# A change to a kernel

A Trainium2 kernel in raw Bass. Each change is traced through the code before it is run; then its result is given, and at the end why.

## The inputs

From the reference program:

~~~python
kernel_name = 'mk_sandwich_d1_jaxref_r4_2019e7'
~~~

The reference program's inputs, by name, type and shape:

~~~text
L0_attn_x: float32 [4, 1024, 512]
L0_attn_w_qkv: float32 [1536, 512]
L0_attn_b_qkv: float32 [1536]
L0_attn_w_out: float32 [512, 512]
L0_attn_b_out: float32 [512]
L0_ffn_router_weight: float32 [8, 512]
L0_ffn_gate_up_proj: float32 [8, 704, 512]
L0_ffn_down_proj: float32 [8, 512, 352]
L0_ffn_sh_gate_w: float32 [1408, 512]
L0_ffn_sh_up_w: float32 [1408, 512]
L0_ffn_sh_down_w: float32 [512, 1408]
L0_ffn_shared_gate_w: float32 [1, 512]
~~~

## The kernel

This version passes the check below. Parts that the changes do not touch are left out, as marked.

~~~python
import itertools
import math
from contextlib import ExitStack
import numpy as np
import concourse.bass as bass
from concourse import mybir
ALU = mybir.AluOpType
ACT = mybir.ActivationFunctionType
F32 = mybir.dt.float32
F32R = mybir.dt.float32r
I32 = mybir.dt.int32
AX = mybir.AxisListType
P = 128
D = 512
KT = D // P
HEADS, HD = 16, 32
GH = P // HD
G = HEADS // GH
TOK = 512
NC = TOK // P
NB = 8
SEQ = 1024
NCH = NB * NC
E, I_MOE, I_SH = 8, 352, 1408
NT = I_SH // P
NF = NB * NT
R = E + 1
EPS = 1e-5
RSQRT_GUESS = float(0x5F3759DF)
UNIT = 768
WGU, WDN = 2, 3
RAW = 3
NW = 16
WAS = 4
WAR = 2 * KT
RWW = (KT - 1) * R + P
GT = 256
NG = (2 * NB * TOK + E * (GT - 1)) // GT
SUB = GT // P
NJ = NG * SUB
NZ = NG // 3
ZROWS = NJ * P // NZ
GU = 2 * I_MOE
DT = 3
DROWS = (P, P, I_MOE - 2 * P)
XG = 8
FW = 16
LEAD = 8
FINALS_FROM = 4
DX = D + 2
NY = 4
BEFORE = 7
INTERLEAVED = 62
PERIOD, FILL_FROM = 44, 60
F_MOE = BEFORE * NT
PLACES = {
# ... lines 57 to 59 left out
    "N1": (3.45, 4, 5.45, 6.45,),
    "T1": (5.2, 6.53, 7.2, 8.2,),
    "wa": (7.18, 7.36, 7.54, 7.72, 10.45, 10.01, 12.45, 13.45, 14.45, 15.45, 16.45, 17.3, 23.15, 23.3, 23.45, 23.6,),
    "QK": (10, 11, 12, 13.15, 14, 15, 16, 16.71,),
    "xr": (24, 24.3, 44.45, 44.67,),
    "Z": (16.22, 18.45, 20.6, 21.3, 25.39, 26.39, 28.54, 28.94, 33.94, 33.63, 36.79, 37.49, 42.17, 43.65, 45.1, 45.87,),
    "KT": (18, 27.12, 35.35, 42.87,),
    "S": (19, 20, 22, 23.75, 27.39, 27.94, 30.85, 30.94, 35.49, 36.49, 38.49, 39.49, 43.87, 44.87, 46.87, 47.87,),
    "V": (21.15, 21.85, 23.3, 23.85,),
    "IP": (21.6, 24.6, 29.39, 31.94, 37.79, 40.49, 46.32, 48.87,),
    "ST": (25, 32.94, 41.49, 49.87,),
    "OUT": (28.27, 35.39, 43.94, 50.87,),
    "LO": (36.6, 51,),
    "LN": (37.6, 53.57,),
    "L": (38.45, 53.52,),
    "LX": (39.23, 54.8,),
    "x1o": (41.23, 39.67, 54.3, 52.1,),
    "T2": (41.6, 42.6, 56, 56.74,),
    "xto": (58.7,),
    "R1": (57.21,),
    "R2": (58.88,),
    "SM1": (59.42,),
    "SM2": (60.46,),
    "SM3": (61.11,),
    "SM4": (61.47,),
    "CM": (63.97,),
    "RK": (64.43,),
    "sc": (61.09,),
    "PG": (66.45,),
# ... lines 89 to 91 left out
OPENING = {
# ... lines 93 to 109 left out
ARGS = {"Z": (NC, G), "S": (NC, G), "IP": (NC, 2)}
def attention_offsets(a):
    s = []
    for kind, places in PLACES.items():
        if a == 0:
            places = OPENING.get(kind, places)
        shape = ARGS.get(kind, (len(places),) if len(places) > 1 else ())
        for args, at in zip(itertools.product(*(range(n) for n in shape)), places):
            s.append((at, (kind, a, *args)))
    if a == 0:
        for i in range(NZ):
            s.append((20 + 8 * (i // G) + i % G, ("zf", a, i)))
    return s
# ... lines 123 to 142 left out
def ffn_last(n):
    return [("HH", n), ("HL", n)] + ffn_down(n)
def ffn_down(n):
    f, t = divmod(n, NT)
    out = [("DN", n)]
    if t == NT - 1:
        for c in range(NC):
            out += [("EV", f, c), ("sho", f, c)]
    return out
# ... lines 152 to 155 left out
    def split(kind, n):
        if g + 1 < NG and live:
            out.append((kind, g + 1, n))
# ... lines 159 to 170 left out
        out += [("GU", j, 2), ("GU", j, 3), ("MS", j)]
    if j:
        out += [("MD", j - 1), ("yo", j - 1)]
        if j - 1 + XG < NJ:
            out += [("xg", j - 1 + XG)]
    for n in ((2, 3) if s == 0 else (1, 2)):
        split("WG" if s == 0 else "WD", n)
    if live:
        if s == 0 and g + 3 < NG:
            out += [("rgu", g + 3)]
        if s == 1 and g + 2 < NG:
            out += [("rdn", g + 2)]
    return out
def final_chunk(q):
    return [("FX", q), ("fo", q)]
PASSES = {"T1": 2, "QK": 12, "V": 12, "KT": 2, "S": 4, "IP": 6, "ST": 4, "OUT": 12, "T2": 2, "R1": 12, "R2": 2, "RK": 1,
          "GA": 12, "UP": 12, "DN": 12}
def passes(pieces):
    return sum(PASSES.get(p[0], 0) for p in pieces)
def schedule():
    seq = []
    placed = sorted(((PERIOD * a + at, piece) for a in range(NB) for at, piece in attention_offsets(a)),
                    key=lambda x: x[0])
    parts = [p for n in range(INTERLEAVED) for p in ffn_parts(n)]
    total = sum(max(1, passes([p])) for at, p in placed if at >= FILL_FROM) + sum(passes(p) for p in parts)
    given, filled = 0, 0
    for at, piece in placed:
        if at >= FILL_FROM:
            if not given:
                seq += [("raw", u) for u in range(RAW)]
                for half in range(2):
# ... lines 202 to 254 left out
PIECES = schedule()
PARTS = {"N1A": "V", "N1B": "V", "N1": "A", "W": "AV", "T1": "PAV", "QK": "PA", "V": "PV", "KT": "PV", "Z": "A", "S": "PV",
         "IP": "PAV", "ST": "PV", "OUT": "PV", "LO": "V", "LN": "A", "L": "V", "LX": "A", "T2": "PAV", "R1": "PA", "R2": "PV",
         "SM1": "AV", "SM2": "V", "SM3": "V", "SM4": "V", "CM": "V", "RK": "PV", "PG": "V",
         "SPL": "AV", "GA": "P", "UP": "P", "SI": "AV", "HH": "A", "HL": "V", "DN": "P", "EV": "A",
         "WG": "AV", "WD": "AV", "GU": "P", "HT": "PAV", "XT": "PAV", "MS": "AV", "MD": "PA",
# ... lines 261 to 263 left out
ORDER = {e: [p for p in PIECES if e in PARTS[p[0]]] for e in "PAVSG"}
PLACE = {e: {p: i + 1 for i, p in enumerate(ORDER[e])} for e in "PAV"}
BANKED = [p for p in ORDER["P"] if p[0] in
          ("T1", "QK", "V", "KT", "S", "IP", "ST", "OUT", "T2", "R1", "R2", "RK")]
ALONE = sum(p in BANKED for p in ORDER["P"][:ORDER["P"].index(("GA", 0))])
BANK = {p: i % 8 if i < ALONE else 6 + i % 2 for i, p in enumerate(BANKED)}
def bank_before(piece):
    i = BANKED.index(piece)
    return next((p for p in reversed(BANKED[:i]) if BANK[p] == BANK[piece]), None)
def last_alone(bank):
    return next(p for p in reversed(BANKED[:ALONE]) if BANK[p] == bank)
def done(engine, *piece):
    return PLACE[engine][piece]
R_THR = 0
R_LE = R_THR + 16
R_GIDX = R_LE + E * E
R_PCOL = R_GIDX + NG
R_TRI = R_PCOL + 1
R_W = R_TRI + P
def build(nc, x, w_att, w_ffn, w_gu, w_dn, w_router, b_qk, b_v, b_out, t_mask, t_dq, t_dk, t_lam, t_blk, t_ident,
          t_rank, t_newton, t_route, t_ids, out):
    x_d = x.rearrange("(b c p) d -> b c p d", b=NB, c=NC)
    out_d = out.rearrange("(n p) d -> n p d", p=P)
    xt_d = nc.dram_tensor("xt_scratch", [NB, 2, P, KT * TOK], F32, kind="Internal").ap()
    acc_d = nc.dram_tensor("ffn_out", [NB * TOK + GT, D], F32, kind="Internal").ap()
    ws_d = nc.dram_tensor("att_w_split", [NW, 2, P, D], F32, kind="Internal").ap()
    xs_d = nc.dram_tensor("x1_normed_by_expert", [NJ * P, DX], F32, kind="Internal").ap()
    wgu_d = w_gu.rearrange("e p n -> (e p) n")
    wdn_d = w_dn.rearrange("e p n -> (e p) n")
    with ExitStack() as ctx:
        def sb(name, shape, dt=F32, scope=ctx):
            return scope.enter_context(nc.sbuf_tensor(name, [P] + shape, dt))
        def sem(name):
            return ctx.enter_context(nc.semaphore(name))
        ident = sb("identity", [P])
        newton = sb("newton", [4])
        rank = sb("rank", [E])
        route = sb("route", [R_W])
        ones = sb("ones", [P])
        oh = [sb(f"one_hot{k}", [NCH, E]) for k in range(2)]
# ... lines 304 to 316 left out
        shs = sb("shared_staged", [2, D])
        def ffn_small(scope, tag):
            hid = sb("hidden" + tag, [TOK], scope=scope)
            return (hid, hid, sb("hidden_hi" + tag, [TOK], F32R, scope=scope),
                    sb("hidden_lo" + tag, [TOK], F32R, scope=scope))
        phase1 = ExitStack()
        small1 = ffn_small(phase1, "")
        mask = sb("decay_mask", [HEADS, P], scope=phase1)
        dq = sb("decay_q", [G, P], scope=phase1)
        dk = sb("decay_k", [D], scope=phase1)
        lam = sb("state_decay", [G], scope=phase1)
        blk = sb("own_block", [P], scope=phase1)
        bqk = sb("bias_qk", [8], scope=phase1)
        bv = sb("bias_v", [D], scope=phase1)
        bo = sb("bias_out", [D], scope=phase1)
        rw_hi = sb("router_hi", [RWW], F32R, scope=phase1)
        rw_lo = sb("router_lo", [RWW], F32R, scope=phase1)
        wa_hi = sb("att_w_hi", [WAS, D], F32R, scope=phase1)
        wa_lo = sb("att_w_lo", [WAS, D], F32R, scope=phase1)
        xin = sb("x_in", [NC, D], scope=phase1)
        nst = sb("x_stats", [NC, 6], scope=phase1)
        nmv = sb("x_mean_var", [NC, 2], scope=phase1)
        nvs = sb("x_var_scaled", [4, NC], scope=phase1)
        nrstd, nrtmp = sb("x_rstd", [NC], scope=phase1), sb("x_rstd_tmp", [NC], scope=phase1)
        nshift = sb("x_shift", [NC], scope=phase1)
        pst, pmv = sb("pair_stats", [2, 6], scope=phase1), sb("pair_mean_var", [2, 2], scope=phase1)
        pvs, prtmp = sb("pair_var_scaled", [4, 2], scope=phase1), sb("pair_rstd_tmp", [2], scope=phase1)
        orstd, oshift = sb("projected_rstd", [2], scope=phase1), sb("projected_shift", [2], scope=phase1)
        lrstd, lshift = sb("x1_rstd", [2], scope=phase1), sb("x1_shift", [2], scope=phase1)
        xn2 = sb("x1_normed", [NC, DX], scope=phase1)
        xa_hi = sb("x_normedT_hi", [KT, TOK], F32R, scope=phase1)
        xa_lo = sb("x_normedT_lo", [KT, TOK], F32R, scope=phase1)
        xs_hi = sb("xT_staged_hi", [KT, TOK], F32R, scope=phase1)
        xs_lo = sb("xT_staged_lo", [KT, TOK], F32R, scope=phase1)
        qT = sb("qT", [G, TOK], scope=phase1)
        kT = sb("kT", [G, TOK], scope=phase1)
# ... lines 353 to 362 left out
        x1 = sb("x1", [2, D], scope=phase1)
        lgT = state_new[:, :, :].rearrange("p g d -> p (g d)")
        lg = sb("logits", [NC, R], scope=phase1)
        sm = {n: sb("router_" + n, [NC, w], scope=phase1) for n, w in [
            ("max", 1), ("d", E), ("e", E), ("z", 1), ("sum", 1), ("rcp", 1), ("p", E), ("m1", 1), ("m2", 1),
            ("oh", E), ("key", E), ("km", 1), ("s", 1), ("rs", 1)]}
        chosen = sb("chosen", [NC, E], scope=phase1)
        before = sb("chosen_before", [NC + 1, E], scope=phase1)
        posE = sb("pos_by_expert", [NC, E], scope=phase1)
        posT = sb("pos_masked", [2, NC, E], scope=phase1)
        cnt, pages, new, cum, page_end, page_base, away, fresh, had, had_end = (sb(n, [E], scope=phase1) for n in (
            "count", "pages", "pages_new", "pages_cum", "page_end", "page_base", "page_away", "page_fresh", "pages_had",
            "pages_had_end"))
        total = sb("pages_total", [1], scope=phase1)
        owner, owner_new, later = (sb(n, [NG], scope=phase1) for n in ("page_owner", "page_owner_new", "page_later"))
        above = sb("count_above", [E, 16], scope=phase1)
        upto_new = sb("pages_new_upto", [E, E], scope=phase1)
        past = sb("page_past", [NG, E], scope=phase1)
        rw_raw = xn2[:, 1, 0:RWW]
        unused_row = [xn2[:, 2 + i, :] for i in range(SUB)]
        raw_flat = raw[:, :, :].rearrange("p r u -> p (r u)")
        def wa_raw(u):
            i = u % WAR
            if i < KT:
                return raw_flat[:, i * D:(i + 1) * D]
            return (shs if i < KT + 2 else o)[:, i % 2, :]
        phase1.close()
        phase2 = ExitStack()
        sgm = sb("moe_silu", [2, I_MOE], scope=phase2)
        hidm = sb("moe_hidden", [2, I_MOE], scope=phase2)
        ht_hi = sb("moe_hT_hi", [DT, P], F32R, scope=phase2)
        ht_lo = sb("moe_hT_lo", [DT, P], F32R, scope=phase2)
        y = sb("moe_y", [NY, D], scope=phase2)
        xg = sb("moe_x", [XG, DX], scope=phase2)
# ... lines 397 to 414 left out
        ps = ctx.enter_context(nc.psum_tensor("banks", [P, 8, D], F32))
# ... lines 416 to 419 left out
        mxt, mht = ps[:, 6, :], ps[:, 7, 0:DT * P]
        const_in, late_in = sem("const_in"), sem("late_const_in")
        const_v, const_a, const_p = sem("const_v"), sem("const_a"), sem("const_p")
        p_piece, a_piece, v_piece = sem("pe_piece"), sem("act_piece"), sem("dve_piece")
        v_step = sem("dve_step")
# ... lines 425 to 443 left out
        N_CONST, N_LATE = 3, 11
        def small(n):
            return small1 if n < F_MOE else small3
        def pool_piece(pool, kind, *args):
# ... lines 448 to 463 left out
            elif kind == "xto":
                a, = args
                pool.wait_ge(v_piece, done("V", "T2", a, NC - 1))
                pool.dma_start(out=xt_d[a, 0], in_=xs_hi[:, :, :].rearrange("p k t -> p (k t)").bitcast(F32)).then_inc(xt_out, 16)
                pool.dma_start(out=xt_d[a, 1], in_=xs_lo[:, :, :].rearrange("p k t -> p (k t)").bitcast(F32)).then_inc(xt_out, 16)
            elif kind == "sc":
                a, = args
                pool.wait_ge(v_piece, max(done("V", "RK", a), done("V", "SM4", a)))
                if a == 0:
                    pool.wait_ge(xs_zero, 16 * SUB * NZ)
                for k in range(2):
                    for c in range(NC):
                        pool.indirect_dma_start(
                            out=xs_d[:, :], out_offset=bass.IndirectOffsetOnAxis(ap=posi[:, NC * a + c, k:k + 1], axis=0),
                            in_=xn2[:, c, :], in_offset=None).then_inc(xs_out[c], 16)
                    if k == 0:
                        for c in range(NC):
                            pool.wait_ge(xs_out[c], 32 * a + 16)
                        pool.tensor_copy(xn2[:, :, D], cw2[:, :]).then_inc(second_weight, 1)
                        pool.wait_ge(second_weight, a + 1)
            elif kind == "sho":
# ... lines 485 to 526 left out
        def last_use(a, u):
            if u < 0:
                a, u = a - 1, u + NW
            return ("QK", a, u) if u < 8 else ("V" if u < 12 else "OUT", a, NC - 1)
        def w_landed(a, u):
            return 32 * ((a - 1) * (NW // WAS) + u // WAS + 1)
        def sp_piece(sp, kind, *args):
            if kind == "xin":
                a, c = args
                if a:
                    sp.wait_ge(p_piece, done("P", "T1", a - 1, c))
                sp.dma_start(out=xin[:, c, :], in_=x_d[a, c]).then_inc(x_in[c], 16)
            elif kind == "xr":
# ... lines 540 to 598 left out
        def fin_in_count(q):
            return 16 * (q // FW + 1)
        def three(pe, out_ap, l_hi, l_lo, r_hi, r_lo, start, stop):
            pe.matmul(out_ap, l_hi, r_hi, start=start, stop=False)
            pe.matmul(out_ap, l_hi, r_lo, start=False, stop=False)
            return pe.matmul(out_ap, l_lo, r_hi, start=False, stop=stop)
        def bank_of(piece):
            return ps[:, BANK[piece], :]
        def pe_evicted(pe, old):
            if "A" in PARTS[old[0]]:
                pe.wait_ge(a_piece, done("A", *old))
            if "V" in PARTS[old[0]]:
                pe.wait_ge(v_piece, done("V", *old))
        def pe_bank(pe, piece):
            old = bank_before(piece)
            if old:
                pe_evicted(pe, old)
            return bank_of(piece)
        def pe_attention(pe, piece):
            kind, a, *args = piece
            b = pe_bank(pe, piece)
            if kind in ("T1", "T2"):
                c, = args
                pe.wait_ge(a_piece, done("A", "N1", a, c) if kind == "T1" else done("A", "LX", a, c // 2))
                normed = xn2[:, c, 0:D] if kind == "T2" else xin[:, c, :]
                for k in range(KT):
                    mm = pe.transpose(b[:, k * P:(k + 1) * P], normed[:, k * P:(k + 1) * P], ident[:, :])
            elif kind == "QK":
# ... lines 627 to 631 left out
                if m == 0:
                    pe.wait_ge(v_piece, done("V", "T1", a, NC - 1))
                for k in range(KT):
                    ks = slice(k * P, (k + 1) * P)
                    mm = three(pe, b, wa_hi[:, m % WAS, ks], wa_lo[:, m % WAS, ks], xa_hi[:, k, :], xa_lo[:, k, :],
                               k == 0, k == KT - 1)
            elif kind == "V":
                c, = args
                cs = slice(c * P, (c + 1) * P)
                if c == 0:
                    if a:
# ... lines 643 to 646 left out
                for k in range(KT):
                    mm = three(pe, b, xa_hi[:, k, cs], xa_lo[:, k, cs], wa_hi[:, k, :], wa_lo[:, k, :],
                               k == 0, k == KT - 1)
            elif kind == "KT":
                c, = args
                if c == 0:
                    pe.wait_ge(a_piece, done("A", "QK", a, 7))
                for g in range(G):
                    mm = pe.transpose(b[:, g * P:(g + 1) * P], kT[:, g, c * P:(c + 1) * P], ident[:, :])
            elif kind == "S":
                c, g = args
                pe.wait_ge(a_piece, done("A", "Z", a, c, g))
                mm = pe.matmul(b, kT[:, g, c * P:(c + 1) * P], qz[:, g % 2].rearrange("p h t -> p (h t)"),
                               start=True, stop=True)
            elif kind == "IP":
                c, half = args
                pe.wait_ge(v_piece, max(done("V", "S", a, c, 2 * half + 1), done("V", "V", a, c), done("V", "KT", a, c)))
                for gl in range(2):
                    g = 2 * half + gl
                    cols = slice(gl * P, (gl + 1) * P)
                    pe.matmul(b[:, cols], state[:, g, :], qd[:, g, :], start=(gl == 0), stop=False,
                              skip_group_check=True)
                    for j in range(GH):
                        r = slice(j * HD, (j + 1) * HD)
                        mm = pe.matmul(b[r, cols], v[:, c, g * P + j * HD:g * P + (j + 1) * HD],
                                       probs[:, g % 2, j, :], start=False, stop=(gl == 1), skip_group_check=True)
            elif kind == "ST":
                c, = args
                for g in range(G):
                    gs = slice(g * P, (g + 1) * P)
                    mm = pe.matmul(b[:, gs], kd[:, gs], v[:, c, gs], start=True, stop=True)
            elif kind == "OUT":
                c, = args
                if c == 0:
                    if a:
                        for k in range(KT):
                            pe.wait_ge(wa_in[k], w_landed(a, 12 + k))
                    else:
                        pe.wait_ge(v_piece, done("V", "W", a, 15))
                pe.wait_ge(v_piece, done("V", "IP", a, c, 1))
                for k in range(KT):
                    mm = three(pe, b, oT_hi[:, k, :], oT_lo[:, k, :], wa_hi[:, k, :], wa_lo[:, k, :],
                               k == 0, k == KT - 1)
            elif kind == "R1":
                pe.wait_ge(v_piece, done("V", "T2", a, NC - 1))
                for k in range(KT):
                    ks = slice(k * R, k * R + P)
                    mm = three(pe, b, rw_hi[:, ks], rw_lo[:, ks], xs_hi[:, k, :], xs_lo[:, k, :],
                               k == 0, k == KT - 1)
            elif kind == "R2":
                pe.wait_ge(a_piece, done("A", "R1", a))
                for c in range(NC):
                    mm = pe.matmul(b[:, c * R:(c + 1) * R], lgT[0:R, c * P:(c + 1) * P], ident[0:R, 0:R],
                                   start=True, stop=True)
            elif kind == "RK":
                pe.wait_ge(v_piece, done("V", "CM", a))
                pe.matmul(b[:, 0:(NC + 1) * E], ones[:, :], before[:, :, :].rearrange("p c e -> p (c e)"),
                          start=True, stop=False)
                mm = pe.matmul(b[:, 0:NC * E], route[:, R_TRI:R_TRI + P], chosen[:, :, :].rearrange("p c e -> p (c e)"),
                               start=False, stop=True)
            mm.then_inc(p_piece, 1)
        def pe_ffn(pe, kind, n):
            f, t = divmod(n, NT)
            if kind in ("GA", "UP"):
                if kind == "GA":
                    pe.wait_ge(v_piece, done("V", "SPL", n, 1))
                    if n:
                        pe.wait_ge(a_piece, done("A", "SI", n - 1))
# ... lines 715 to 722 left out
                for k in range(KT):
                    ks = slice(part * D + k * P, part * D + (k + 1) * P)
                    if kind == "GA" and t == 0:
                        pe.wait_ge(xt_in[k], 32 * (f + 1))
                    mm = three(pe, dst, wgu_hi[:, n % WGU, ks], wgu_lo[:, n % WGU, ks],
                               xt_hi[:, k, :], xt_lo[:, k, :], k == 0, k == KT - 1)
            else:
# ... lines 730 to 733 left out
                for c in range(NC):
                    cs = slice(c * P, (c + 1) * P)
                    if n == 0:
                        pe_evicted(pe, last_alone(c))
                    elif t == 0:
                        pe.wait_ge(a_piece, done("A", "EV", f - 1, c))
                    mm = three(pe, acc[:, c, :], h_hi[:, cs], h_lo[:, cs], wdn_hi[:, n % WDN, :], wdn_lo[:, n % WDN, :],
                               t == 0, t == NT - 1)
            mm.then_inc(p_piece, 1)
        def pe_moe(pe, kind, j, *args):
            g = j // SUB
# ... lines 745 to 775 left out
            elif kind == "MD":
# ... lines 777 to 782 left out
                for i, rows in enumerate(DROWS):
                    mm = three(pe, mout[j % 2], ht_hi[0:rows, i, :], ht_lo[0:rows, i, :], dn_hi[0:rows, g % 2, i, :],
                               dn_lo[0:rows, g % 2, i, :], i == 0, i == DT - 1)
            mm.then_inc(p_piece, 1)
        def chunked(b):
            return b.rearrange("p (k t) -> p k t", t=P)
        def act_attention(act, piece):
# ... lines 790 to 793 left out
            if kind in ("T1", "T2"):
                c, = args
                if a and c == 0:
                    act.wait_ge(p_piece, done("P", *(("V", a - 1, NC - 1) if kind == "T1" else ("R1", a - 1))))
                    if kind == "T2":
                        act.wait_ge(xt_out, 32 * a)
                op = act.copy((xa_hi if kind == "T1" else xs_hi)[:, :, c * P:(c + 1) * P], chunked(b))
            elif kind == "N1":
                c, = args
# ... lines 803 to 811 left out
            elif kind == "LX":
# ... lines 813 to 817 left out
                for i in range(2):
                    if a:
                        act.wait_ge(xs_out[2 * h + i], 32 * a)
                    op = act.activation(xn2[:, 2 * h + i, 0:D], x1[:, i, :], ACT.Identity, bias=lshift[:, i:i + 1],
                                        scale=lrstd[:, i:i + 1])
            elif kind == "W":
                u, = args
                act.wait_ge(wr_in[u % WAR], 16 * (u // WAR + 1))
                if u >= WAS:
                    act.wait_ge(p_piece, done("P", *last_use(a, u - WAS)))
                    act.wait_ge(ws_out[u % WAS], 32 * (u // WAS))
                op = act.copy(wa_hi[:, u % WAS, :], wa_raw(u))
            elif kind == "QK":
                m, = args
                dst = qT if m < G else kT
# ... lines 833 to 836 left out
            elif kind == "Z":
                c, g = args
                if (c, g) == (0, 0):
                    act.wait_ge(a_piece, done("A", "QK", a, G - 1))
                if 4 * c + g >= 2:
                    act.wait_ge(p_piece, done("P", "S", a, *divmod(4 * c + g - 2, G)))
                for j in range(GH):
                    r = slice(j * HD, (j + 1) * HD)
                    op = act.copy(qz[r, g % 2, j, :], qT[r, g, c * P:(c + 1) * P])
            elif kind == "IP":
                c, half = args
                if half == 0 and c > 0:
                    act.wait_ge(p_piece, done("P", "OUT", a, c - 1))
                elif half == 0 and a:
                    act.wait_ge(p_piece, done("P", "OUT", a - 1, NC - 1))
                op = act.copy(oT_hi[:, 2 * half:2 * half + 2, :], chunked(b[:, 0:2 * P]))
            elif kind == "R1":
                op = act.copy(lgT[0:R, :], b[0:R, :])
            elif kind == "SM1":
                act.wait_ge(v_piece, done("V", "SM1", a))
                act.activation(sm["z"][:, :, :], lg[:, :, E:R], ACT.Exp, scale=-1.0)
                op = act.activation(sm["e"][:, :, :], sm["d"][:, :, :], ACT.Exp)
            op.then_inc(a_piece, 1)
        def act_ffn(act, kind, n, *args):
            sg, hid, h_hi, h_lo = small(n)
            if kind == "SPL":
                half, = args
                u = 2 * n + half
                act.wait_ge(raw_in[u % RAW], 16 * (u // RAW + 1))
                if n >= WGU:
                    act.wait_ge(p_piece, done("P", "UP", n - WGU))
                if half:
                    if n >= WDN:
                        act.wait_ge(p_piece, done("P", "DN", n - WDN))
                    act.copy(wgu_hi[:, n % WGU, UNIT:], raw[:, u % RAW, 0:2 * D - UNIT])
                    op = act.copy(wdn_hi[:, n % WDN, :], raw[:, u % RAW, 2 * D - UNIT:])
                else:
                    op = act.copy(wgu_hi[:, n % WGU, 0:UNIT], raw[:, u % RAW, :])
            elif kind == "SI":
                act.wait_ge(p_piece, done("P", "GA", n))
# ... lines 877 to 879 left out
            elif kind == "HH":
                act.wait_ge(v_piece, done("V", "SI", n))
                if n:
                    act.wait_ge(p_piece, done("P", "DN", n - 1))
                op = act.copy(h_hi[:, :], hid[:, :])
            op.then_inc(a_piece, 1)
        def act_evict(act, f, c):
            q = NC * f + c
            act.wait_ge(p_piece, done("P", "DN", f * NT + NT - 1))
            if q >= 2:
                act.wait_ge(sh_out[c % 2], 16 * (q // 2))
            act.wait_ge(v_piece, done("V", "SM4", f))
            act.activation(shs[:, c % 2, :], acc[:, c, :], ACT.Copy, scale=sig[:, q:q + 1]).then_inc(a_piece, 1)
        def act_moe(act, kind, i, *args):
            if kind == "WG":
                k, = args
                act.wait_ge(rgu_in[i % 2], 16 * (i // 2 + 1))
                if i >= 2:
                    act.wait_ge(p_piece, done("P", "GU", SUB * (i - 1) - 1, k))
                op = act.copy(gu_hi[:, i % 2, k, :], rgu[:, i % 2, k * GU:(k + 1) * GU])
            elif kind == "WD":
                k, = args
                act.wait_ge(rdn_in, 16 * (i + 1))
                if i >= 2:
                    act.wait_ge(p_piece, done("P", "MD", SUB * (i - 1) - 1))
                op = act.copy(dn_hi[:, i % 2, k, :], rdn[:, k * D:(k + 1) * D])
            elif kind == "XT":
                act.wait_ge(p_piece, done("P", "XT", i))
                if i >= 2:
                    act.wait_ge(p_piece, done("P", "GU", i - 2, KT - 1))
                op = act.copy(mx_hi[:, i % 2, :, :], chunked(mxt))
            elif kind == "HT":
                act.wait_ge(p_piece, done("P", "HT", i))
# ... lines 913 to 926 left out
        def act_final(act, q):
            b, c = divmod(q, NC)
            act.wait_ge(v_piece, done("V", "FR", b))
            act.activation(fsh[:, q, :], fsh[:, q, :], ACT.Identity, bias=fshift[:, b % 2, c:c + 1],
                           scale=frstd[:, b % 2, c:c + 1]).then_inc(a_piece, 1)
        steps = [0]
        def chain(ve, op):
            steps[0] += 1
            op.then_inc(v_step, 1)
            ve.wait_ge(v_step, steps[0])
# ... lines 937 to 950 left out
        def normalisers(ve, mean_var, n, vs, y_, t, shift):
            rsqrt(ve, mean_var[:, :, 1], n, vs, y_, t)
            return ve.scalar_tensor_tensor(out=shift, in0=mean_var[:, :, 0], scalar=-1.0, in1=y_, op0=ALU.mult,
                                           op1=ALU.mult)
        def pair_stats(ve, src):
            for i in range(2):
                op = ve.bn_stats(pst[:, i, :], src[:, i, :])
            chain(ve, op)
            for i in range(2):
                op = ve.bn_aggr(pmv[:, i, :], pst[:, i, :])
            chain(ve, op)
        def wide(t):
            return t.to_broadcast([P, NC, E])
        def first_of_largest(ve, src, largest, onehot):
            chain(ve, ve.tensor_reduce(sm[largest][:, :, :], sm[src][:, :, :], AX.X, ALU.max))
            chain(ve, ve.tensor_tensor(sm["oh"][:, :, :], sm[src][:, :, :], wide(sm[largest][:, :, :]), ALU.is_equal))
            chain(ve, ve.tensor_tensor(sm["key"][:, :, :], sm["oh"][:, :, :],
                                       rank[:, :].unsqueeze(1).to_broadcast([P, NC, E]), ALU.mult))
            chain(ve, ve.tensor_reduce(sm["km"][:, :, :], sm["key"][:, :, :], AX.X, ALU.max))
            return ve.tensor_tensor(onehot, sm["key"][:, :, :], wide(sm["km"][:, :, :]), ALU.is_equal)
        def dve_attention(ve, piece):
# ... lines 972 to 999 left out
            elif kind == "V":
                if a:
                    ve.wait_ge(p_piece, done("P", "ST", a - 1, args[0]))
                op = ve.tensor_tensor(v[:, args[0], :], b, bv[:, :], ALU.add)
            elif kind == "KT":
                c, = args
                if c == 0:
                    if a % (SEQ // TOK) == 0:
                        ve.memset(state[:, :, :], 0.0)
                    ve.wait_ge(a_piece, done("A", "QK", a, G - 1))
                ve.tensor_tensor(qd[:, :, :], qT[:, :, c * P:(c + 1) * P], dq[:, :, :], ALU.mult)
                op = ve.tensor_tensor(kd[:, :], b, dk[:, :], ALU.mult)
# ... lines 1012 to 1028 left out
            elif kind == "LO":
                h, = args
                ve.wait_ge(v_piece, done("V", "OUT", a, 2 * h + 1))
                pair_stats(ve, o)
                op = normalisers(ve, pmv, 2, pvs[:, :, :], orstd[:, :], prtmp[:, :], oshift[:, :])
# ... lines 1034 to 1047 left out
            elif kind == "SM1":
                ve.wait_ge(v_piece, done("V", "R2", a))
                l8 = lg[:, :, 0:E]
                chain(ve, ve.tensor_reduce(sm["max"][:, :, :], l8, AX.X, ALU.max))
# ... lines 1052 to 1113 left out
            elif kind == "PG":
                gidx = route[:, R_GIDX:R_GIDX + NG]
                pcol = route[:, R_PCOL:R_PCOL + 1]
                ve.wait_ge(v_piece, done("V", "RK", a))
                ve.tensor_scalar(later[:, :], gidx, total[:, 0:1], None, ALU.is_ge)
                ve.tensor_tensor(past[:, :, :], gidx.unsqueeze(2).to_broadcast([P, NG, E]),
# ... lines 1120 to 1135 left out
        def dve_ffn(ve, kind, n, *args):
# ... lines 1137 to 1154 left out
            elif kind == "HL":
                ve.wait_ge(a_piece, done("A", "HH", n))
                op = ve.tensor_tensor(h_lo[:, :], hid[:, :], h_hi[:, :].bitcast(F32), ALU.subtract)
            op.then_inc(v_piece, 1)
        def dve_moe(ve, kind, i, *args):
            ve.wait_ge(a_piece, done("A", kind, i, *args))
            if kind == "WG":
                k, = args
                op = ve.tensor_tensor(gu_lo[:, i % 2, k, :], rgu[:, i % 2, k * GU:(k + 1) * GU],
                                      gu_hi[:, i % 2, k, :].bitcast(F32), ALU.subtract)
            elif kind == "WD":
                k, = args
                op = ve.tensor_tensor(dn_lo[:, i % 2, k, :], rdn[:, k * D:(k + 1) * D], dn_hi[:, i % 2, k, :].bitcast(F32),
                                      ALU.subtract)
            elif kind == "XT":
                op = ve.tensor_tensor(mx_lo[:, i % 2, :, :], chunked(mxt), mx_hi[:, i % 2, :, :].bitcast(F32), ALU.subtract)
            elif kind == "HT":
                op = ve.tensor_tensor(ht_lo[:, :, :], chunked(mht), ht_hi[:, :, :].bitcast(F32), ALU.subtract)
            elif kind == "MS":
                if i >= 2:
# ... lines 1175 to 1196 left out
        block = ctx.enter_context(nc.Block())
        ATT = ("N1A", "N1B", "N1", "W", "T1", "QK", "V", "KT", "Z", "S", "IP", "ST", "OUT", "LO", "LN", "L", "LX", "T2", "R1", "R2",
               "SM1", "SM2", "SM3", "SM4", "CM", "RK", "PG")
        FFN = ("SPL", "GA", "UP", "SI", "HH", "HL", "DN")
        MOE = ("WG", "WD", "GU", "HT", "XT", "MS", "MD")
        @block.sync
        def _(sp):
            for p in ORDER["S"]:
                sp_piece(sp, *p)
            for i in range(FW):
                sp.wait_ge(out_stored[i], 16 * (NCH // FW))
        @block.gpsimd
        def _(pool):
            for i in range(SUB):
                pool.memset(unused_row[i], 0.0).then_inc(const_p, 1)
            pool.dma_start(out=rw_raw, in_=w_router).then_inc(late_in, 16)
            pool.dma_start(out=bv[:, :], in_=b_v.partition_broadcast(P)).then_inc(late_in, 16)
            pool.dma_start(out=bo[:, :], in_=b_out.partition_broadcast(P)).then_inc(late_in, 16)
            for dst, src in ((mask, t_mask), (dq, t_dq), (dk, t_dk), (lam, t_lam), (blk, t_blk), (rank, t_rank),
                             (route, t_route), (ids, t_ids)):
                pool.dma_start(out=dst[tuple([slice(None)] * len(dst.shape))], in_=src).then_inc(late_in, 16)
            for p in ORDER["G"]:
                pool_piece(pool, *p)
        @block.tensor
        def _(pe):
            pe.wait_ge(const_in, 16 * N_CONST)
            for p in ORDER["P"]:
                if p == ("R1", 0):
                    pe.wait_ge(const_v, 8)
                    pe.wait_ge(const_a, 1)
                if p[0] in ATT:
                    pe_attention(pe, p)
                elif p[0] in FFN:
                    pe_ffn(pe, *p)
                else:
                    pe_moe(pe, *p)
        @block.scalar
        def _(act):
            for dst, src in ((newton, t_newton), (ident, t_ident), (bqk, b_qk)):
                act.dma_start(out=dst[:, :], in_=src).then_inc(const_in, 16)
            act.wait_ge(const_v, 7)
            for p in ORDER["A"]:
                if p == ("QK", 0, 0):
                    act.wait_ge(const_in, 16 * N_CONST)
                elif p == ("LN", 0, 0):
                    act.wait_ge(late_in, 16 * N_LATE)
                    act.copy(rw_hi[:, :], rw_raw).then_inc(const_a, 1)
                if p[0] in ATT:
                    act_attention(act, p)
                elif p[0] in FFN:
                    act_ffn(act, *p)
                elif p[0] in MOE:
                    act_moe(act, *p)
                elif p[0] == "EV":
                    act_evict(act, *p[1:])
                else:
                    act_final(act, *p[1:])
        @block.vector
        def _(ve):
            ve.memset(qz[:, :, :, :], 0.0).then_inc(const_v, 1)
            ve.memset(state[:, :, :], 0.0).then_inc(const_v, 1)
            ve.memset(ones[:, :], 1.0).then_inc(const_v, 1)
            for t in (had, had_end, total, owner):
                ve.memset(t[:, :], 0.0).then_inc(const_v, 1)
            late = next(p for p in ORDER["V"] if p[0] in ("V", "KT"))
            for p in ORDER["V"]:
                if p == ("N1B", 0):
                    ve.wait_ge(const_in, 16 * N_CONST)
                elif p == late:
                    ve.wait_ge(late_in, 16 * N_LATE)
                    ve.wait_ge(const_p, SUB)
                    for i in range(SUB):
                        ve.tensor_copy(unused_row[i][:, D + 1:DX].bitcast(I32), ids[:, NCH + i:NCH + i + 1]).then_inc(unused_id, 1)
                elif p == ("L", 0, 0):
                    ve.wait_ge(const_a, 1)
                    ve.tensor_tensor(rw_lo[:, :], rw_raw, rw_hi[:, :].bitcast(F32), ALU.subtract).then_inc(const_v, 1)
                if p[0] in ATT:
                    dve_attention(ve, p)
                elif p[0] in FFN:
                    dve_ffn(ve, *p)
                elif p[0] in MOE:
                    dve_moe(ve, *p)
                else:
                    dve_final(ve, *p)
def decay_tables():
    start = 2.0 ** (-2.0 ** (-(math.log2(HEADS) - 3)))
    slope = np.array([start ** (i + 1) for i in range(HEADS)], np.float32).astype(np.float64)
    pos = np.arange(P)
    diff = pos[None, :] - pos[:, None]
    mask = np.where(diff >= 0, np.exp(-slope[:, None, None] * np.maximum(diff, 0)), 0.0)
    head = np.arange(D) // HD
    dq = np.exp(-slope[head][:, None] * (pos + 1))
    dk = np.exp(-slope[head][None, :] * (P - 1 - pos)[:, None])
    own = (pos[:, None] // HD == pos[None, :] // HD).astype(np.float64)
    lam = np.ascontiguousarray(np.exp(-slope * P)[head].reshape(G, P).T)
    f = np.float32
    return {
        "mask": np.ascontiguousarray(mask.transpose(1, 0, 2)).astype(f),
        "dq": np.ascontiguousarray(dq.reshape(G, P, P).transpose(1, 0, 2)).astype(f),
        "dk": dk.astype(f),
        "lam": lam.astype(f),
        "blk": own.astype(f),
        "ident": np.eye(P, dtype=f),
        "rank": np.tile(np.arange(E, 0, -1, dtype=f), (P, 1)),
        "newton": np.tile(np.array([64, -64, -16, -4], f), (P, 1)),
    }
def route_table():
    f = np.float32
    t = np.zeros((P, R_W), f)
    e, p, g = np.arange(E), np.arange(P), np.arange(NG)
    t[:, R_THR:R_THR + 16] = GT * np.arange(16)
    t[:, R_LE:R_LE + E * E] = (e[None, :] <= e[:, None]).reshape(-1)
    t[:, R_GIDX:R_GIDX + NG] = GT * g
    t[:, R_PCOL] = p
    t[:, R_TRI:R_TRI + P] = p[:, None] < p[None, :]
    return t
def kernel(L0_attn_x, L0_attn_w_qkv, L0_attn_b_qkv, L0_attn_w_out, L0_attn_b_out, L0_ffn_router_weight,
           L0_ffn_gate_up_proj, L0_ffn_down_proj, L0_ffn_sh_gate_w, L0_ffn_sh_up_w, L0_ffn_sh_down_w,
           L0_ffn_shared_gate_w):
    import concourse.bacc as bacc
    from concourse.bass_utils import run_bass_kernel_spmd
    A = np.asarray
    x = A(L0_attn_x)
    wT = A(L0_attn_w_qkv).T
    qk = wT[:, :2 * D].reshape(KT, P, 8, P).transpose(2, 1, 0, 3).reshape(8, P, D)
    w_att = np.concatenate([qk, wT[:, 2 * D:].reshape(KT, P, D), A(L0_attn_w_out).T.reshape(KT, P, D)], 0)
    def stationary(w):
        return w.reshape(NT, P, KT, P).transpose(0, 3, 2, 1).reshape(NT, P, D)
    w_ffn = np.concatenate([stationary(A(L0_ffn_sh_gate_w)), stationary(A(L0_ffn_sh_up_w)),
                            A(L0_ffn_sh_down_w).T.reshape(NT, P, D)], 2)
    w_ffn = w_ffn.reshape(NT, P, 2, UNIT).transpose(0, 2, 1, 3)
    gu = A(L0_ffn_gate_up_proj)
    w_gu = gu.transpose(0, 2, 1).reshape(E, KT, P, GU).transpose(0, 2, 1, 3).reshape(E, P, KT * GU)
    w_dn = np.zeros((E, DT * P, D), gu.dtype)
    w_dn[:, :I_MOE] = A(L0_ffn_down_proj).transpose(0, 2, 1)
    w_dn = w_dn.reshape(E, DT, P, D).transpose(0, 2, 1, 3).reshape(E, P, DT * D)
    rw = np.concatenate([A(L0_ffn_router_weight), A(L0_ffn_shared_gate_w)], 0)
    w_router = np.zeros((P, RWW), rw.dtype)
    w_router[:, :KT * R] = rw.T.reshape(KT, P, R).transpose(1, 0, 2).reshape(P, KT * R)
    b = A(L0_attn_b_qkv)
    t = decay_tables()
    arrays = {
        "x": x.reshape(-1, D), "w_att": w_att, "w_ffn": w_ffn, "w_gu": w_gu, "w_dn": w_dn, "w_router": w_router,
        "b_qk": b[:2 * D].reshape(8, P).T, "b_v": b[2 * D:], "b_out": A(L0_attn_b_out),
        "t_mask": t["mask"], "t_dq": t["dq"], "t_dk": t["dk"], "t_lam": t["lam"], "t_blk": t["blk"],
        "t_ident": t["ident"], "t_rank": t["rank"], "t_newton": t["newton"], "t_route": route_table(), "t_ids": (np.arange(P)[:, None] + P * np.arange(NCH + SUB)[None, :]).astype(np.int32),
    }
    arrays = {n: np.ascontiguousarray(a) for n, a in arrays.items()}
    nc = bacc.Bacc("TRN2", target_bir_lowering=False, num_devices=1)
    args = {n: nc.dram_tensor(n, list(a.shape), mybir.dt.from_np(a.dtype), kind="ExternalInput").ap()
            for n, a in arrays.items()}
    out = nc.dram_tensor("out", [NB * TOK, D], F32, kind="ExternalOutput").ap()
    build(nc, **args, out=out)
    r = run_bass_kernel_spmd(nc, [arrays], core_ids=[0])
    return r.results[0]["out"].reshape(x.shape)
~~~

## The check

Each version is built for the chip and then run in the instruction-level simulator with its race detector on. The run must end, and the outputs must be finite and agree with the reference within bounds. A version can fail by a data race, a semaphore race, a deadlock, NaN or inf, wrong values, a read of memory that it has not written, or a refusal by the build. The simulator fills memory that was never written with NaN and refuses most reads of bytes that still belong to an earlier tile. The race detector takes semaphore waits and drains, with what follows from them, as order. Queue order serves between TensorE's matmuls and transposes, except in the row-tile case below; on another engine it does not order a compute instruction's write after an earlier compute instruction's read, whatever the distance. It also counts as data races, when nothing orders them, two engines on one PSUM bank and 32-partition quadrant, reads included; two matmuls from different row tiles of one tiling mode into one bank and quadrant; and two Pool instructions in which different Q7 cores both read or both write the same 16 partitions, the cores being counted from each operand's start partition. A wait on an engine's compute instruction covers its earlier compute instructions. Most reads of SBUF or PSUM bytes last written under another tensor's name are refused, padding included.

## Change 1, to the kernel above

~~~diff
--- before.py
+++ after.py
@@ -33,7 +33,7 @@
 NW = 16
 WAS = 4
 WAR = 2 * KT
-RWW = (KT - 1) * R + P
+RWW = KT * R
 GT = 256
 NG = (2 * NB * TOK + E * (GT - 1)) // GT
 SUB = GT // P
@@ -183,7 +183,7 @@
     return out
 def final_chunk(q):
     return [("FX", q), ("fo", q)]
-PASSES = {"T1": 2, "QK": 12, "V": 12, "KT": 2, "S": 4, "IP": 6, "ST": 4, "OUT": 12, "T2": 2, "R1": 12, "R2": 2, "RK": 1,
+PASSES = {"T1": 2, "QK": 12, "V": 12, "KT": 2, "S": 4, "IP": 6, "ST": 4, "OUT": 12, "T2": 2, "R1": 8, "R2": 2, "RK": 1,
           "GA": 12, "UP": 12, "DN": 12}
 def passes(pieces):
     return sum(PASSES.get(p[0], 0) for p in pieces)
@@ -279,7 +279,8 @@
 R_GIDX = R_LE + E * E
 R_PCOL = R_GIDX + NG
 R_TRI = R_PCOL + 1
-R_W = R_TRI + P
+R_SUM = R_TRI + P
+R_W = R_SUM + R
 def build(nc, x, w_att, w_ffn, w_gu, w_dn, w_router, b_qk, b_v, b_out, t_mask, t_dq, t_dk, t_lam, t_blk, t_ident,
           t_rank, t_newton, t_route, t_ids, out):
     x_d = x.rearrange("(b c p) d -> b c p d", b=NB, c=NC)
@@ -329,8 +330,8 @@
         bqk = sb("bias_qk", [8], scope=phase1)
         bv = sb("bias_v", [D], scope=phase1)
         bo = sb("bias_out", [D], scope=phase1)
-        rw_hi = sb("router_hi", [RWW], F32R, scope=phase1)
-        rw_lo = sb("router_lo", [RWW], F32R, scope=phase1)
+        rw = sb("router_hi_lo", [(KT - 1) * 2 * R + P], F32R, scope=phase1)
+        rw_halves = rw[:, 0:KT * 2 * R].rearrange("p (k h r) -> p k h r", h=2, r=R)
         wa_hi = sb("att_w_hi", [WAS, D], F32R, scope=phase1)
         wa_lo = sb("att_w_lo", [WAS, D], F32R, scope=phase1)
         xin = sb("x_in", [NC, D], scope=phase1)
@@ -378,7 +379,7 @@
         above = sb("count_above", [E, 16], scope=phase1)
         upto_new = sb("pages_new_upto", [E, E], scope=phase1)
         past = sb("page_past", [NG, E], scope=phase1)
-        rw_raw = xn2[:, 1, 0:RWW]
+        rw_raw = xn2[:, 1, 0:RWW].rearrange("p (k r) -> p k r", r=R)
         unused_row = [xn2[:, 2 + i, :] for i in range(SUB)]
         raw_flat = raw[:, :, :].rearrange("p r u -> p (r u)")
         def wa_raw(u):
@@ -690,13 +691,14 @@
             elif kind == "R1":
                 pe.wait_ge(v_piece, done("V", "T2", a, NC - 1))
                 for k in range(KT):
-                    ks = slice(k * R, k * R + P)
-                    mm = three(pe, b, rw_hi[:, ks], rw_lo[:, ks], xs_hi[:, k, :], xs_lo[:, k, :],
-                               k == 0, k == KT - 1)
+                    both = rw[:, k * 2 * R:k * 2 * R + P]
+                    pe.matmul(b, both, xs_hi[:, k, :], start=k == 0, stop=False)
+                    mm = pe.matmul(b, both, xs_lo[:, k, :], start=False, stop=k == KT - 1)
             elif kind == "R2":
                 pe.wait_ge(a_piece, done("A", "R1", a))
                 for c in range(NC):
-                    mm = pe.matmul(b[:, c * R:(c + 1) * R], lgT[0:R, c * P:(c + 1) * P], ident[0:R, 0:R],
+                    mm = pe.matmul(b[:, c * R:(c + 1) * R], lgT[0:2 * R, c * P:(c + 1) * P],
+                                   route[0:2 * R, R_SUM:R_SUM + R],
                                    start=True, stop=True)
             elif kind == "RK":
                 pe.wait_ge(v_piece, done("V", "CM", a))
@@ -851,7 +853,7 @@
                     act.wait_ge(p_piece, done("P", "OUT", a - 1, NC - 1))
                 op = act.copy(oT_hi[:, 2 * half:2 * half + 2, :], chunked(b[:, 0:2 * P]))
             elif kind == "R1":
-                op = act.copy(lgT[0:R, :], b[0:R, :])
+                op = act.copy(lgT[0:2 * R, :], b[0:2 * R, :])
             elif kind == "SM1":
                 act.wait_ge(v_piece, done("V", "SM1", a))
                 act.activation(sm["z"][:, :, :], lg[:, :, E:R], ACT.Exp, scale=-1.0)
@@ -1209,7 +1211,7 @@
         def _(pool):
             for i in range(SUB):
                 pool.memset(unused_row[i], 0.0).then_inc(const_p, 1)
-            pool.dma_start(out=rw_raw, in_=w_router).then_inc(late_in, 16)
+            pool.dma_start(out=xn2[:, 1, 0:RWW], in_=w_router).then_inc(late_in, 16)
             pool.dma_start(out=bv[:, :], in_=b_v.partition_broadcast(P)).then_inc(late_in, 16)
             pool.dma_start(out=bo[:, :], in_=b_out.partition_broadcast(P)).then_inc(late_in, 16)
             for dst, src in ((mask, t_mask), (dq, t_dq), (dk, t_dk), (lam, t_lam), (blk, t_blk), (rank, t_rank),
@@ -1240,7 +1242,7 @@
                     act.wait_ge(const_in, 16 * N_CONST)
                 elif p == ("LN", 0, 0):
                     act.wait_ge(late_in, 16 * N_LATE)
-                    act.copy(rw_hi[:, :], rw_raw).then_inc(const_a, 1)
+                    act.copy(rw_halves[:, :, 0, :], rw_raw).then_inc(const_a, 1)
                 if p[0] in ATT:
                     act_attention(act, p)
                 elif p[0] in FFN:
@@ -1269,7 +1271,7 @@
                         ve.tensor_copy(unused_row[i][:, D + 1:DX].bitcast(I32), ids[:, NCH + i:NCH + i + 1]).then_inc(unused_id, 1)
                 elif p == ("L", 0, 0):
                     ve.wait_ge(const_a, 1)
-                    ve.tensor_tensor(rw_lo[:, :], rw_raw, rw_hi[:, :].bitcast(F32), ALU.subtract).then_inc(const_v, 1)
+                    ve.tensor_tensor(rw_halves[:, :, 1, :], rw_raw, rw_halves[:, :, 0, :].bitcast(F32), ALU.subtract).then_inc(const_v, 1)
                 if p[0] in ATT:
                     dve_attention(ve, p)
                 elif p[0] in FFN:
@@ -1309,6 +1311,8 @@
     t[:, R_GIDX:R_GIDX + NG] = GT * g
     t[:, R_PCOL] = p
     t[:, R_TRI:R_TRI + P] = p[:, None] < p[None, :]
+    for h in range(2):
+        t[h * R:(h + 1) * R, R_SUM:R_SUM + R] = np.eye(R)
     return t
 def kernel(L0_attn_x, L0_attn_w_qkv, L0_attn_b_qkv, L0_attn_w_out, L0_attn_b_out, L0_ffn_router_weight,
            L0_ffn_gate_up_proj, L0_ffn_down_proj, L0_ffn_sh_gate_w, L0_ffn_sh_up_w, L0_ffn_sh_down_w,
@@ -1331,8 +1335,7 @@
     w_dn[:, :I_MOE] = A(L0_ffn_down_proj).transpose(0, 2, 1)
     w_dn = w_dn.reshape(E, DT, P, D).transpose(0, 2, 1, 3).reshape(E, P, DT * D)
     rw = np.concatenate([A(L0_ffn_router_weight), A(L0_ffn_shared_gate_w)], 0)
-    w_router = np.zeros((P, RWW), rw.dtype)
-    w_router[:, :KT * R] = rw.T.reshape(KT, P, R).transpose(1, 0, 2).reshape(P, KT * R)
+    w_router = rw.T.reshape(KT, P, R).transpose(1, 0, 2).reshape(P, KT * R)
     b = A(L0_attn_b_qkv)
     t = decay_tables()
     arrays = {
~~~

### Trace

1. The hunks, in order.
   - `RWW = KT * R`: 3·9+128 = 155 becomes 4·9 = 36, the width of the staged router weights.
   - `PASSES["R1"]` goes from 12 to 8, a weight used by `schedule()`.
   - `R_SUM = R_TRI + P` and `R_W = R_SUM + R`: the `route` table grows by 9 columns.
   - `rw_hi` and `rw_lo` (155 columns each) become one `rw` of (KT-1)·2·R+P = 54+128 = 182 columns in F32R, with the view `rw_halves` over columns 0 to 71.
   - `rw_raw` becomes a `[P, 4, 9]` view of `xn2[:, 1, 0:36]`.
   - PE `R1`: two matmuls per k with `both` as stationary, into `bank_of(R1)`.
   - PE `R2`: contraction over 18 partitions of `lgT` against `route[0:18, R_SUM:R_SUM+9]`.
   - ACT `R1`: copies 18 rows instead of 9 into `lgT`.
   - Pool: the DMA destination is `xn2[:, 1, 0:RWW]`.
   - ACT before `("LN", 0, 0)` writes `rw_halves[:, :, 0, :]`; VectorE before `("L", 0, 0)` writes `rw_halves[:, :, 1, :]`.
   - Host: two stacked identities in the route table; `w_router` loses its zero padding.

2. Staging of the raw weights. The host array is now [128, 36], made by `rw.T.reshape(KT, P, R).transpose(1, 0, 2).reshape(P, KT * R)`, so column k·9+r holds weight r of block k. The Pool DMA puts it in `xn2[:, 1, 0:36]`, with shapes equal on both sides. Is the view consistent? `rw_raw` splits 36 into k=4, r=9, and that is the host's order. The `unused_row` memsets touch `xn2` rows 2 and 3, not row 1. ACT reads after `act.wait_ge(late_in, 16 * N_LATE)`, and N_LATE = 11 still equals 3 + 8 DMAs. The staging closes.

3. Which columns of `rw` are written? Index (k, h, r) of `rw_halves` is column k·18 + h·9 + r.
   - ACT's copy, h=0: columns 0–8, 18–26, 36–44, 54–62.
   - VectorE's subtract, h=1: columns 9–17, 27–35, 45–53, 63–71.
   - Together that is exactly 0–71. Columns 72–181 receive nothing from either instruction.

   Both operands are SBUF tensors of matching [128, 4, 9] shape, and the F32R output is rounded on write as for the earlier pair. VectorE waits for `const_a` ≥ 1 before reading ACT's half, so the two writes are ordered.

4. Which columns of `rw` does the PE read? `both = rw[:, k * 2 * R:k * 2 * R + P]`:
   - k=0: columns 0–127, of which 72–127 are unwritten (56 columns).
   - k=1: columns 18–145, of which 72–145 are unwritten.
   - k=3: columns 54–181, of which 72–181 are unwritten (110 of 128).

   In the version before, `w_router` was `np.zeros((P, RWW))` with RWW = 155, and `rw_hi[:, :]` and `rw_lo[:, :]` were copied in full, so columns 36–154 held zeros. The change removes that zero fill from the host, and narrows both device writes, to 72 columns together, while the stationary slice keeps 128 columns.

5. Could another instruction fill columns 72–181? The VectorE opening memsets cover `qz`, `state`, `ones`, `had`, `had_end`, `total` and `owner`; the Pool memsets cover `unused_row`. No printed line writes `rw` elsewhere. The name `rw` is introduced inside `build` by this diff, and its hunks contain no memset of it. The omitted lines are unchanged from a version in which `build` had no buffer of that name. `phase1.close()` lets later tensors take the same addresses, but their writes would carry another tensor's name, and such a read is refused too. The gap is therefore real on every schedule.

6. Does it matter that only the first rows are used? Stationary column m feeds output partition m. For partitions 0–17 the sums use columns k·18 to k·18+17, all written: partition r gets w_hi·(x_hi+x_lo), and partition 9+r gets w_lo·(x_hi+x_lo). ACT copies only `b[0:2 * R, :]`, so the bad partitions 18–127 of the bank go no further by this path, and the final logits could be finite and right. The matmul itself nevertheless reads never-written SBUF as its stationary operand, and the check fails on the read, whatever becomes of the product.

7. `R2`: is the new operand legal and ordered? `lgT[0:18, ...]` and `route[0:18, ...]` both start at partition 0 and are F32, with 18 contraction rows. The host sets `t[h * R:(h + 1) * R, R_SUM:R_SUM + R] = np.eye(R)` for h = 0 and 1, so the product is the hi row plus the lo row. Before `("R1", 0)` the PE waits for `const_a` ≥ 1, and ACT's increment comes after its `late_in` wait, so the `route` DMA is covered. ACT's wider copy writes all 18 rows of `lgT` in `R1`, and the PE waits for `done("A", "R1", a)`. Nothing fails here.

8. `R1` accumulation. `start` is true only on the first matmul at k=0 and `stop` only on the last. The Trainium skill's PSUM page says that the first matmul of a group clears the bits over the bank and that later ones add, which these flags respect. Eight matmuls match `PASSES` 8, and `mm` is bound to the last one, which carries the `p_piece` increment.

9. The `PASSES` change moves placements in `schedule()`, whose filling loop is left out; its effect on a cycle of waits is not visible. SBUF falls by 128 columns (310 to 182) and rises by 9 in `route`, so space is not a concern.

10. Weighing. The certain fault is the first `R1` of a=0, whose k=0 matmul reads `rw` columns 72–127 before anything has written them. It happens on every schedule, and no earlier instruction touched by the diff is seen to fail. A label of NaN on the way is the nearest alternative, since the fill is NaN and lands in unused partitions of the bank. The forecast is a failure by a read of never-written memory.

Verdict before the run: it reads memory that it has not written, or goes out of bounds (chance of passing: 4 in 100).

### Result

The version read memory that it had not written, or went out of bounds.

~~~text
RuntimeError: Attempt to read data for sbuf tensor router_hi_lo (id: 38) accessed memory that's partially uninitialized
~~~

## Trying a fix

Steps 3 to 5 of the trace found this fault: the message's `router_hi_lo` is `rw`, whose columns 72 to 181 nobody fills, so a slice `both` is partially uninitialized. The repair can supply zeros there; the host padding, copied by ACT before its `const_a` increment, reuses existing waits.

~~~diff
--- before.py
+++ after.py
@@ -34,5 +34,5 @@
 WAS = 4
 WAR = 2 * KT
-RWW = KT * R
+RWW = KT * R + P - 2 * R
 GT = 256
 NG = (2 * NB * TOK + E * (GT - 1)) // GT
@@ -380,5 +380,5 @@
         upto_new = sb("pages_new_upto", [E, E], scope=phase1)
         past = sb("page_past", [NG, E], scope=phase1)
-        rw_raw = xn2[:, 1, 0:RWW].rearrange("p (k r) -> p k r", r=R)
+        rw_raw = xn2[:, 1, 0:KT * R].rearrange("p (k r) -> p k r", r=R)
         unused_row = [xn2[:, 2 + i, :] for i in range(SUB)]
         raw_flat = raw[:, :, :].rearrange("p r u -> p (r u)")
@@ -1243,4 +1243,5 @@
                 elif p == ("LN", 0, 0):
                     act.wait_ge(late_in, 16 * N_LATE)
+                    act.copy(rw[:, KT * 2 * R:], xn2[:, 1, KT * R:RWW])
                     act.copy(rw_halves[:, :, 0, :], rw_raw).then_inc(const_a, 1)
                 if p[0] in ATT:
@@ -1336,5 +1337,6 @@
     w_dn = w_dn.reshape(E, DT, P, D).transpose(0, 2, 1, 3).reshape(E, P, DT * D)
     rw = np.concatenate([A(L0_ffn_router_weight), A(L0_ffn_shared_gate_w)], 0)
-    w_router = rw.T.reshape(KT, P, R).transpose(1, 0, 2).reshape(P, KT * R)
+    w_router = np.zeros((P, RWW), rw.dtype)
+    w_router[:, :KT * R] = rw.T.reshape(KT, P, R).transpose(1, 0, 2).reshape(P, KT * R)
     b = A(L0_attn_b_qkv)
     t = decay_tables()
~~~

The new copy writes 110 columns, 72 to 181, from staged columns 36 to 145, which fit in a row of 514. It precedes the copy that raises `const_a`, so the waits of PE and VectorE cover it, and no count changes. The existing F32R copy form is kept. What remains is a second fault that the refused read hid, in `R2` or in the schedule moved by `PASSES`, whose loop is partly left out. Chance of passing: 86 in 100.

The patched version passed the check.

The run confirms that zeros in columns 72 to 181 end the refused read and that no second fault lay behind it; the patched version was not run on a chip. The patch cures the fault: it writes the bytes and adds no wait. It gives up the narrow `w_router`, which is 146 columns wide instead of 36 (in the kernel before it was 155), and adds one ACT copy of 110 columns. The packed `rw`, the eight matmuls and the weight `"R1": 8` stay, and they passed together, none tested alone.

## Why change 1 failed

The deciding rule is the stated check, confirmed by the message: a plain matmul's read of SBUF bytes that the version has not written fails. In the kernel before, host zeros in `w_router` and full-width writes to `rw_hi` and `rw_lo` covered all 155 columns.

By the code only the checker objects: stationary column m feeds output partition m, and `act.copy(lgT[0:2 * R, :], b[0:2 * R, :])` takes only partitions 0 to 17, whose columns are all written. Chip behaviour was not run.

The trace in hindsight. The cause was reached. Step 4 decided it, by setting the slices against the 72 written columns of step 3; its counts hold: 56 unwritten columns at k=0 and 110 at k=3. Step 5 closed the search for another writer, though part of `build` is left out; the message and the `act.copy` of the patched version settle that doubt. Step 6 rightly separated the read from the values, which leaves NaN in the outputs out of reach by that path. Step 9 rested on left-out lines of `schedule()` and left the new placements open; the patched version keeps `"R1": 8` and passed, so that order of pieces runs to its end.

To carry over. When small weights are packed into a buffer that matmuls read in fixed 128-column slices, compare the columns written with the last slice's end. Padding inside such a matmul's slice that feeds only unused output partitions must still be written for this check.
